# Softmax-collect phase: the opening score reorder, its transposes and the first forward scan cut into two pieces, and the closing copy of exponentials shared between Vector and Scalar

A Trainium2 kernel in raw Bass, reviewed for correctness before it was run.

## The reference

~~~python
import numpy as np
import jax
import jax.numpy as jnp
def _softmax(x, axis=-1):
    return jax.nn.softmax(x, axis=axis)
def _gelu(x):
    return jax.nn.gelu(x, approximate=True)
def _silu(x):
    return jax.nn.silu(x)
def _sigmoid(x):
    return jax.nn.sigmoid(x)
def _layernorm(x, axis=-1, eps=1e-05):
    m = jnp.mean(x, axis=axis, keepdims=True)
    v = jnp.var(x, axis=axis, keepdims=True)
    return (x - m) / jnp.sqrt(v + eps)
def _scatter_add(tgt, idx, src, axis=0):
    return tgt.at[idx].add(src)
def _segment_sum(src, seg, n):
    return jax.ops.segment_sum(src, seg, n)
kernel_name = 'mk_gnn_resnorm_d1_gnn_r8_e66906'
def setup_inputs(seed: int=0):
    np.random.seed(seed)
    _w = jnp.asarray
    def _rec_inputs():
        import jax
        import jax.numpy as jnp
        _gk = jax.random.key(seed)
        x = -6.415e-05 + 1 * jax.random.normal(jax.random.fold_in(_gk, 1), (2500, 512), jnp.float32)
        src = jax.random.randint(jax.random.fold_in(_gk, 2), (40000,), 0, 2500, jnp.int32)
        dst = jax.random.randint(jax.random.fold_in(_gk, 3), (40000,), 0, 2500, jnp.int32)
        _o = jnp.argsort(dst, stable=True)
        src = src[_o]
        dst = dst[_o]
        edge_type_10 = jax.random.randint(jax.random.fold_in(_gk, 12), (40000,), 0, 10, jnp.int32)
        edge_weight = 0.000747931 + 0.998196 * jax.random.normal(jax.random.fold_in(_gk, 13), (40000,), jnp.float32)
        return (x, src, dst, edge_type_10, edge_weight)
    x, src, dst, edge_type_10, edge_weight = _rec_inputs()
    def _L0_gnn_setup():
        import jax, jax.numpy as jnp
        import numpy as np
        N, E, H, D, C, L = (2500, 40000, 8, 64, 512, 2)
        def layer_norm(x, g, b, eps=1e-05):
            mu = x.mean(-1, keepdims=True)
            var = ((x - mu) ** 2).mean(-1, keepdims=True)
            return (x - mu) / jnp.sqrt(var + eps) * g + b
        key = jax.random.key(seed)
        ks = jax.random.split(key, 14)
        s = 0.02
        x = jax.random.normal(ks[0], (N, C), jnp.float32)
        edge_index = jax.random.randint(ks[1], (2, E), 0, N, jnp.int32)
        edge_type = jax.random.randint(ks[2], (E,), 0, 10, jnp.int32)
        edge_repre = jax.random.normal(ks[3], (E,), jnp.float32)
        Wq = jax.random.normal(ks[4], (L, C, C), jnp.float32) * s
        Wk = jax.random.normal(ks[5], (L, C, C), jnp.float32) * s
        Wv = jax.random.normal(ks[6], (L, C, C), jnp.float32) * s
        Ws = jax.random.normal(ks[7], (L, C, C), jnp.float32) * s
        bq = jnp.zeros((L, C), jnp.float32)
        bk = jnp.zeros((L, C), jnp.float32)
        bv = jnp.zeros((L, C), jnp.float32)
        bs = jnp.zeros((L, C), jnp.float32)
        W1 = jax.random.normal(ks[8], (C, 2 * C), jnp.float32) * s
        b1 = jnp.zeros((2 * C,), jnp.float32)
        W2 = jax.random.normal(ks[9], (2 * C, C), jnp.float32) * s
        b2 = jnp.zeros((C,), jnp.float32)
        ln_g = jnp.ones((C,), jnp.float32)
        ln_b = jnp.zeros((C,), jnp.float32)
        return {'x': x, 'edge_index': edge_index, 'edge_type': edge_type, 'edge_repre': edge_repre, 'Wq': Wq, 'bq': bq, 'Wk': Wk, 'bk': bk, 'Wv': Wv, 'bv': bv, 'Ws': Ws, 'bs': bs, 'W1': W1, 'b1': b1, 'W2': W2, 'b2': b2, 'ln_g': ln_g, 'ln_b': ln_b}
    _L0_gnn_all = _L0_gnn_setup()
    _L0_gnn_in = {k: v for k, v in _L0_gnn_all.items() if k in ('Wq', 'bq', 'Wk', 'bk', 'Wv', 'bv', 'Ws', 'bs', 'W1', 'b1', 'W2', 'b2', 'ln_g', 'ln_b')}
    del _L0_gnn_all
    return {'x': x, 'src': src, 'dst': dst, 'edge_type_10': edge_type_10, 'edge_weight': edge_weight, 'L0_gnn_Wq': _L0_gnn_in['Wq'], 'L0_gnn_bq': _L0_gnn_in['bq'], 'L0_gnn_Wk': _L0_gnn_in['Wk'], 'L0_gnn_bk': _L0_gnn_in['bk'], 'L0_gnn_Wv': _L0_gnn_in['Wv'], 'L0_gnn_bv': _L0_gnn_in['bv'], 'L0_gnn_Ws': _L0_gnn_in['Ws'], 'L0_gnn_bs': _L0_gnn_in['bs'], 'L0_gnn_W1': _L0_gnn_in['W1'], 'L0_gnn_b1': _L0_gnn_in['b1'], 'L0_gnn_W2': _L0_gnn_in['W2'], 'L0_gnn_b2': _L0_gnn_in['b2'], 'L0_gnn_ln_g': _L0_gnn_in['ln_g'], 'L0_gnn_ln_b': _L0_gnn_in['ln_b']}
def reference(x, src, dst, edge_type_10, edge_weight, L0_gnn_Wq, L0_gnn_bq, L0_gnn_Wk, L0_gnn_bk, L0_gnn_Wv, L0_gnn_bv, L0_gnn_Ws, L0_gnn_bs, L0_gnn_W1, L0_gnn_b1, L0_gnn_W2, L0_gnn_b2, L0_gnn_ln_g, L0_gnn_ln_b):
    import jax
    import jax.numpy as jnp
    def _L0_gnn_ref(x, edge_index, edge_type, edge_repre, Wq, bq, Wk, bk, Wv, bv, Ws, bs, W1, b1, W2, b2, ln_g, ln_b):
        import jax, jax.numpy as jnp
        import numpy as np
        N, E, H, D, C, L = (2500, 40000, 8, 64, 512, 2)
        def layer_norm(x, g, b, eps=1e-05):
            mu = x.mean(-1, keepdims=True)
            var = ((x - mu) ** 2).mean(-1, keepdims=True)
            return (x - mu) / jnp.sqrt(var + eps) * g + b
        src, dst = (edge_index[0], edge_index[1])
        enc = x
        scale = 1.0 / jnp.sqrt(jnp.float32(D))
        for l in range(L):
            q = (x @ Wq[l] + bq[l]).reshape(N, H, D)
            k = (x @ Wk[l] + bk[l]).reshape(N, H, D)
            v = (x @ Wv[l] + bv[l]).reshape(N, H, D)
            a = (q[dst] * k[src]).sum(-1) * scale
            amax = jax.ops.segment_max(a, dst, num_segments=N)
            amax = jnp.where(jnp.isfinite(amax), amax, 0.0)
            e = jnp.exp(a - amax[dst])
            denom = jax.ops.segment_sum(e, dst, num_segments=N)
            alpha = e / (denom[dst] + 1e-16)
            agg = jax.ops.segment_sum(alpha[:, :, None] * v[src], dst, num_segments=N).reshape(N, C)
            x = agg + (x @ Ws[l] + bs[l]) + enc
        x = layer_norm(x, ln_g, ln_b)
        x = jax.nn.relu(x @ W1 + b1) @ W2 + b2 + x
        x = layer_norm(x, ln_g, ln_b)
        return x + enc
    edge_index = jnp.stack([src, dst])
    x = _layernorm(x + _L0_gnn_ref(x, edge_index, edge_type_10, edge_weight, L0_gnn_Wq, L0_gnn_bq, L0_gnn_Wk, L0_gnn_bk, L0_gnn_Wv, L0_gnn_bv, L0_gnn_Ws, L0_gnn_bs, L0_gnn_W1, L0_gnn_b1, L0_gnn_W2, L0_gnn_b2, L0_gnn_ln_g, L0_gnn_ln_b), axis=-1)
    return x
_drawn_inputs = setup_inputs
def setup_inputs(seed=0):
    import zlib
    import numpy as np
    out = dict(_drawn_inputs(seed))
    spreads = {'L0_gnn_bq': (0.0, 0.8),
     'L0_gnn_bk': (0.0, 0.8),
     'L0_gnn_bv': (0.0, 0.1),
     'L0_gnn_bs': (0.0, 0.1),
     'L0_gnn_b1': (0.0, 0.542),
     'L0_gnn_b2': (0.0, 0.1),
     'L0_gnn_ln_g': (1.0, 0.2),
     'L0_gnn_ln_b': (0.0, 0.1)}
    factors = {'L0_gnn_Wq': 5.039, 'L0_gnn_Wk': 4.929}
    for name, (base, spread) in spreads.items():
        noise = np.random.default_rng([zlib.crc32(name.encode()), seed]).standard_normal(out[name].shape)
        drawn = base * np.exp(spread * noise) if base else spread * noise
        out[name] = jnp.asarray(drawn.astype(out[name].dtype))
    for name, factor in factors.items():
        out[name] = (out[name] * factor).astype(out[name].dtype)
    return out
~~~

## The kernel before

This version passed the check below.

Parts that the change does not touch are left out, as marked.

~~~python
import concourse.bass as bass
from concourse import mybir
from contextlib import ExitStack
F32 = mybir.dt.float32
F32R = mybir.dt.float32r
U8 = mybir.dt.uint8
I32 = mybir.dt.int32
ALU = mybir.AluOpType
ACT = mybir.ActivationFunctionType
AX = mybir.AxisListType
P = 128
NODES, EDGES, C, HEADS, LAYERS = 2500, 40000, 512, 8, 2
HID = 2 * C
D = C // HEADS
KC = C // P
FC = HID // P
BLOCKS = -(-NODES // P)
ROWS = BLOCKS * P
TPS = 2
SE = TPS * P
EDGE_ROWS = -(-EDGES // SE)
STEPS = EDGE_ROWS + BLOCKS - 1
TILES = STEPS * TPS
STEP_GROUPS = 2
TABLE = STEP_GROUPS * P
CHUNKS = P // HEADS
CT = TILES // CHUNKS
SLOTS = CT * P
HALF = 8
BODY = 2 * HALF
LISTED = STEPS + HALF
RING, V_RING = HALF, BODY
PRODS = 2
EVS, SUMS = 4, 2
HOT_STEPS, HOTS = 2, 4
PAIR = HOT_STEPS * SE
AGG = C + HEADS
DVE_HEADS1, DVE_HEADS2 = 4, 5
LAST_HEADS1 = 5
XS = 4
LOCALS = 4
BIASES = 4
KEY_BIAS = slice(96, 98)
NONE = 255
OUTS = 3
SIDE = 3 * KC + 1
PER_STEP = -(-OUTS * SIDE // HALF)
BIG = 1e30
PAD_DST = 1 << 20
EPS = 1e-5
assert STEPS % BODY == 0 and TILES % CHUNKS == 0 and STEPS + HALF <= TABLE
Q_BY = 6
# ... lines 53 to 55 left out
class Phase:
    def __init__(self, nc, stack, tag):
        self.nc, self.stack, self.tag, self.sems = nc, stack, tag, []
    def sb(self, name, shape, dt=F32):
        return self.stack.enter_context(self.nc.sbuf_tensor(f"{self.tag}_{name}", shape, dt))
    def ps(self, name, shape):
        return self.stack.enter_context(self.nc.psum_tensor(f"{self.tag}_{name}", shape, F32))
    def sem(self, name):
        self.sems.append(self.nc.alloc_semaphore(f"{self.tag}_{name}"))
# ... lines 65 to 103 left out
def first_keys(nc, k):
    with ExitStack() as stack:
        ph = Phase(nc, stack, "keys0")
        KS = 4
# ... lines 108 to 145 left out
        QUART = 512 // P
        QUARTS = -(-CT // QUART)
# ... lines 148 to 166 left out
        TABLES_AT, KEYS_AT, ENDS_AT = 11, 13, 16
# ... lines 168 to 173 left out
        with nc.Block() as block:
            @block.sync
            def _(sp):
# ... lines 177 to 211 left out
                for u in range(KS):
                    sp.wait_ge(k_stored[u], 16 * (BLOCKS // KS))
                sp.wait_ge(rows_put, 16 * len(bias_rows))
                sp.wait_ge(local_out, 16 * STEP_GROUPS)
                sp.wait_ge(fresh_out, 16)
# ... lines 217 to 231 left out
            def _(pe):
                def turn(b):
# ... lines 234 to 237 left out
                    for c in range(KC):
                        last = nc.tensor.transpose(xt_ps[u][:, c * P:(c + 1) * P], x[:, at, c * P:(c + 1) * P], k.ident[:])
                    last.then_inc(turned, 1)
                def turn_tables():
                    pe.wait_ge(edges_cast, 2)
# ... lines 243 to 263 left out
                def turn_ends():
                    pe.wait_ge(keys_copied, QUARTS)
                    nc.tensor.matmul(key_ps[0:1, 0, 0:P], key_s[:, 0:1], k.ident[:], start=True, stop=True)
                    nc.tensor.matmul(key_ps[0:1, 0, P:2 * P], key_s[:, SLOTS - 1:SLOTS], k.ident[:],
# ... lines 268 to 279 left out
                for b in range(1, BLOCKS):
# ... lines 281 to 286 left out
                    if b == 1:
                        pe.wait_ge(counted, 1)
                        nc.tensor.matmul(small[:, 0:BLOCKS + 1], k.ones[:], count[:], start=True, stop=True).then_inc(summed, 1)
                    if b == TABLES_AT:
                        turn_tables()
# ... lines 292 to 296 left out
            def _(act):
                def load_x(b):
                    act.dma_start(x[:, b % XS, :], k.x[b * P:(b + 1) * P, :]).then_inc(x_in[b % XS], 16)
                def high_part(b):
                    act.wait_ge(turned, b + 1)
                    if b >= XS:
                        act.wait_ge(product, b - XS + 1)
                        act.wait_ge(xt_stored[b % XS], 16 * (b // XS))
                    nc.scalar.activation(flat_xt(b, 0), xt_ps[b % 2][:], ACT.Copy).then_inc(hi_ready, 1)
                def weight_high(i):
                    act.wait_ge(raw_in[i], 16)
                    nc.scalar.activation(split_at[i][0][:], raw[:, i % 2], ACT.Copy).then_inc(w_hi, 1)
                def copy_keys(n):
                    at = slice(n * QUART * P, min((n + 1) * QUART, CT) * P)
                    act.wait_ge(keys_turned, n + 1)
                    nc.scalar.copy(key_s[:, at], key_ps[:, n % 2, 0:at.stop - at.start]).then_inc(keys_copied, 1)
                def take_sources():
                    act.wait_ge(tables_turned, 1)
# ... lines 315 to 322 left out
                for i in range(2):
                    act.wait_ge(k_raw_in[i], 16)
                    nc.scalar.activation(w_k[0][:, half(i)], raw[:, 0, half(i)], ACT.Copy).then_inc(k_hi, 1)
                high_part(1)
                weight_high(1)
                act.wait_ge(rows_in, 16 * len(bias_rows))
                for i in range(len(bias_rows)):
                    at = slice(32 * i, 32 * i + 1)
# ... lines 331 to 346 left out
            def _(dve):
# ... lines 348 to 361 left out
                def low_rows():
# ... lines 363 to 366 left out
                    last.then_inc(rows_split, 1)
                def count_below(first, stop):
                    for b in range(first, stop):
                        last = v.tensor_scalar(below[:, b, :], dst_f[:], float(b * P), 0.0, ALU.is_lt, ALU.add,
# ... lines 371 to 449 left out
                def spread_keys():
                    v.tensor_copy(key8, by_chunk.unsqueeze(3).to_broadcast([P, CT, CHUNKS, HEADS])).then_inc(keys_ready, 1)
                def mark_starts():
                    dve.wait_ge(keys_copied, QUARTS)
                    v.memset(fresh[:, 0:1], 0.0)
                    v.memset(fresh[:, SLOTS:SLOTS + 1], 0.0)
                    link(v.tensor_tensor(fresh[:, 1:SLOTS], key_s[:, 1:SLOTS], key_s[:, 0:SLOTS - 1], ALU.not_equal))
                def scale_starts():
                    v.tensor_scalar(fresh[:, 1:SLOTS], fresh[:, 1:SLOTS], -BIG, None, ALU.mult).then_inc(fresh_known, 1)
                def link_chunks():
                    dve.wait_ge(ends_turned, 1)
# ... lines 461 to 546 left out
def score(nc, k, layer):
    with ExitStack() as stack:
# ... lines 549 to 558 left out
        if later:
            with ExitStack() as early:
                early.enter_context(nc.sbuf_tensor("score_pad", [P, BLOCKS * 2 * C - 2 * KC * C], F32))
                w_raw = early.enter_context(nc.sbuf_tensor("score_w_raw", [P, 2, KC, C], F32))
# ... lines 563 to 585 left out
        LOOPS = STEPS // BODY
        FULL = (BLOCKS - 1) // 2
        PAIRS = HALF // HOT_STEPS
        assert FULL * 2 + 1 == BLOCKS - 1 and LOOPS == FULL + 2
        with nc.Block() as block:
            @block.gpsimd
            def _(pool):
                gather_rows(nc, k, pool, k.k_d, rows, k.src_t[:].rearrange("p s t -> p (s t)"), index, 1, first_index,
                            lambda half, turn, times: pool.wait_ge(index_ready, half + 1), asked, k.k_in, [multiplied])
            @block.sync
            def _(sp):
# ... lines 597 to 784 left out
            def _(act):
                def q_hi(place):
                    act.wait_ge(q_product, place + 1)
                    nc.scalar.activation(q_at(place, 0), new_q[:], ACT.Copy).then_inc(q_high, 1)
                def take_v(half):
                    act.wait_ge(v_product, half + 1)
                    act.wait_ge(v_stored, 16 * (half + 1))
                    nc.scalar.activation(v_out[:], new_v[:], ACT.Copy).then_inc(v_done, 1)
                def keep(half, h, heads):
                    act.wait_ge(act_summed, HALF * half + (HALF + PRODS))
# ... lines 795 to 798 left out
                if later:
                    for i in range(2):
                        act.wait_ge(w_raw_in[i], 16)
                        nc.scalar.activation(split_at[i][0][:], w_raw[:, i], ACT.Copy).then_inc(w_hi, 1)
                def body(it, sides, heads):
                    for s in range(BODY):
# ... lines 805 to 826 left out
def soften_collect(nc, k, layer):
    more = layer + 1 < LAYERS
    with ExitStack() as stack:
# ... lines 830 to 835 left out
        TURNS = 2 * V_RING // HALF
# ... lines 837 to 842 left out
        block_up, order_up = ph.sb("block_up", [1, STEPS], I32), ph.sb("order_up", [1, BLOCKS], I32)
        inv = ph.sb("inv", [P, HEADS])
        with ExitStack() as early:
            fresh, fwd, bwd = (early.enter_context(nc.sbuf_tensor(f"coll{layer}_{n}", [P, w], F32))
                               for n, w in (("fresh", SLOTS + 1), ("fwd", SLOTS), ("bwd", SLOTS)))
        if more:
            w_k = [ph.sb(f"w_k_{part}", [P, KC, C], F32R) for part in ("hi", "lo")]
            with ExitStack() as once:
                raw = once.enter_context(nc.sbuf_tensor("coll_raw", [P, 2, KC // 2, C], F32))
                rows_raw = once.enter_context(nc.sbuf_tensor("coll_rows_raw", [BIASES, C], F32))
                rows_hi, rows_lo = (once.enter_context(nc.sbuf_tensor(f"coll_rows_{part}", [BIASES, C], F32R)) for part in ("hi", "lo"))
            xt = ph.sb("xt", [P, 2, 2, KC, P], F32R)
            x, skip = ph.sb("x", [P, C]), ph.sb("skip", [P, C])
            k_out = ph.sb("k_out", [P, 2, C])
            flat_xt = lambda u, part: xt[:, u, part].rearrange("p c n -> p (c n)")
            half_rows = lambda i: slice(i * KC // 2, (i + 1) * KC // 2)
            matrices, split_at = (k.Wk, k.Wq), (w_k, k.wq)
            bias_rows = (k.bq, k.bv, k.bs, k.bk)
        banks = ph.ps("banks", [P, 8, 512])
        flat_banks = banks[:].rearrange("p b n -> p (b n)")
        big, small, cols = flat_banks[:, 0:6 * 512], banks[:, 6, 0:2 * P], banks[:, 6, 2 * P:2 * P + 2]
        sums = [banks[:, 2 * i:2 * i + 2, 0:AGG // 2] for i in range(SUMS)]
        out_ps, xt_ps = [banks[:, 4, :], banks[:, 5, :]], banks[:, 6, :]
        e_ps = banks[:, 7, 0:2 * HALF * TPS * DVE_HEADS2].rearrange("p (u t h) -> p u t h", u=2, h=DVE_HEADS2)
        iota_ps = banks[:, 7, 512 - P:512]
        sorted_out, turned = ph.sem("sorted_out"), ph.sem("turned")
        ends_ready, ends_turned = ph.sem("ends_ready"), ph.sem("ends_turned")
        carry_ready, carry_turned = ph.sem("carry_ready"), ph.sem("carry_turned")
        max_known = ph.sem("max_known")
        less_max, raised, back, steps = ph.sem("less_max"), ph.sem("raised"), ph.sem("back"), ph.sem("steps")
        e_known, cleared, fresh_in = ph.sem("e_known"), ph.sem("cleared"), ph.sem("fresh_in")
        gathered_before = layer * STEPS // V_RING
        sources_turned, first_index = ph.sem("sources_turned"), ph.sem("first_index")
        index_in = [ph.sem(f"index_in{i}") for i in range(TURNS)]
        asked = ph.sem("asked")
        tables_up = ph.sem("tables_up")
        hot_ready, ev_dve, ev_act = ph.sem("hot_ready"), ph.sem("ev_dve"), ph.sem("ev_act")
        summed, added = ph.sem("summed"), ph.sem("added")
        e_taken, e_placed = ph.sem("e_taken"), ph.sem("e_placed")
        if more:
            raw_in = [ph.sem("raw_in0"), ph.sem("raw_in1")]
            w_hi, w_lo = ph.sem("w_hi"), ph.sem("w_lo")
            rows_in, rows_high, rows_split, rows_put = (ph.sem(n) for n in ("rows_in", "rows_high", "rows_split", "rows_put"))
            skip_in, x_steps, x_ready, x_turned = (ph.sem(n) for n in ("skip_in", "x_steps", "x_ready", "x_turned"))
            hi_ready, lo_ready, product, k_taken = (ph.sem(n) for n in ("hi_ready", "lo_ready", "product", "k_taken"))
            xt_stored, k_stored = ([ph.sem(f"{n}{u}") for u in range(2)] for n in ("xt_stored", "k_stored"))
        LOOPS = STEPS // BODY
        HALVES = STEPS // HALF
        READY = 3
        assert all(-(-STEPS * (j + 1) // (BLOCKS * HALF)) <= j + READY for j in range(BLOCKS - 1)) and HALVES == BLOCKS - 1 + READY
        FIRST = READY // 2 + 1
        scores = k.edge[:].rearrange("p (c g) h -> p g c h", g=CT)
        e_up = k.edge[:, ::-1, :].rearrange("p (c g) h -> p g c h", g=CT)
        flat = lambda x: x[:].rearrange("p h c -> p (h c)")
        flip = lambda x: x[:, ::-1]
        QUART = 4
        QUARTS = -(-CT // QUART)
        back_bank = lambda n: big[:, n % 4 * 512:(n % 4 + 1) * 512]
        def wait_from(eng, sem, count):
            if not isinstance(count, int) or count > 0:
                eng.wait_ge(sem, count)
        def node_block(eng, j):
            return eng.value_load(order_up[0:1, bass.ds(j, 1)], min_val=0, max_val=BLOCKS - 1)
        with nc.Block() as block:
            @block.gpsimd
            def _(pool):
                nc.gpsimd.tensor_copy(src_up[:], flip(k.src_t[:, 0:STEPS].rearrange("p s t -> p (s t)"))).then_inc(sources_turned, 1)
                pool.wait_ge(sources_turned, 1)
                gather_rows(nc, k, pool, k.v_d, rows, src_up[:], index, TURNS - 1, first_index,
                            lambda half, turn, times: pool.wait_ge(index_in[turn], 16 * (times + 1)), asked, k.v_in, [ev_dve, ev_act])
            @block.sync
            def _(sp):
# ... lines 915 to 924 left out
                def first_node(j):
                    return sp.snap(node_block(sp, j) * P)
                def load_skip(j):
                    node = first_node(j)
# ... lines 929 to 945 left out
                    load_skip(half - 2)
                for turn in range(TURNS - 1):
                    sp.sem_inc(index_in[turn], 16)
                sp.wait_ge(first_index, 1)
                load(TURNS - 1, TURNS - 1)
                if not more:
                    with sp.Fori(1, HALVES // TURNS) as it:
                        for turn in range(TURNS):
                            load_when_free(TURNS * it + turn, turn)
                    for half in range(HALVES // TURNS * TURNS, HALVES):
                        load_when_free(half, half % TURNS)
                else:
                    sp.wait_ge(e_known, QUARTS)
                    for i in range(2):
                        load_raw(0, i)
                    for i, b in enumerate(bias_rows):
                        sp.dma_start(rows_raw[i:i + 1, :], b[layer + 1:layer + 2, :]).then_inc(rows_in, 16)
                    for i in range(2):
                        sp.wait_ge(w_lo, i + 1)
                        load_raw(1, i)
                    sp.wait_ge(rows_split, 1)
                    for i in range(BIASES):
                        for part, at in ((rows_hi, 32 * i), (rows_lo, 32 * i + 1)):
                            sp.dma_start(k.bias[at:at + 1, :].bitcast(F32), part[i:i + 1, :].bitcast(F32)).then_inc(rows_put, 16)
                    load_when_free(4, 0)
# ... lines 971 to 980 left out
                    for half in range(16, HALVES):
                        blocks_in(half, half % 4)
                    store_xt(BLOCKS - 2, (BLOCKS - 2) % 2)
                    store_k(BLOCKS - 3, (BLOCKS - 3) % 2)
                    store_xt(BLOCKS - 1, (BLOCKS - 1) % 2)
                    store_k(BLOCKS - 2, (BLOCKS - 2) % 2)
                    store_k(BLOCKS - 1, (BLOCKS - 1) % 2)
                    for u in range(2):
                        sp.wait_ge(xt_stored[u], 16 * (BLOCKS // 2))
                        sp.wait_ge(k_stored[u], 16 * (BLOCKS // 2))
            @block.tensor
            def _(pe):
                pe.wait_ge(sorted_out, 1)
                for g in range(CT):
                    last = nc.tensor.transpose(big[:, g * P:(g + 1) * P], fwd[:, g * P:(g + 1) * P], k.ident[:])
                last.then_inc(turned, 1)
                pe.wait_ge(ends_ready, 1)
                nc.tensor.matmul(small[0:1, 0:P], fwd[:, SLOTS - 1:SLOTS], k.ident[:], start=True, stop=True)
                nc.tensor.matmul(small[0:1, P:2 * P], bwd[:, 0:1], k.ident[:], start=True, stop=True).then_inc(ends_turned, 1)
                pe.wait_ge(carry_ready, 1)
                for i in range(2):
                    last = nc.tensor.matmul(cols[:, i:i + 1], carry_ch[i][:].rearrange("p c h -> p (c h)"),
                                            k.ones[0:1, 0:1], start=True, stop=True)
                last.then_inc(carry_turned, 1)
                for n, g in enumerate(range(0, CT, QUART)):
                    pe.wait_ge(raised, n + 1)
                    if n >= 4:
                        pe.wait_ge(e_known, n - 3)
                    for i in range(g, min(g + QUART, CT)):
                        last = nc.tensor.transpose(back_bank(n)[:, (i - g) * P:(i - g + 1) * P], bwd[:, i * P:(i + 1) * P], k.ident[:])
                    last.then_inc(back, 1)
                def turn(j):
                    pe.wait_ge(x_ready, j + 1)
                    pe.wait_ge(lo_ready, j + 1)
                    for c in range(KC):
                        last = nc.tensor.transpose(xt_ps[:, c * P:(c + 1) * P], x[:, c * P:(c + 1) * P], k.ident[:])
                    last.then_inc(x_turned, 1)
                def key_product(j, u, items):
                    for i in items:
                        if i == 0:
                            pe.wait_ge(lo_ready, j + 2)
                            wait_from(pe, k_taken, j - 1)
                        c, m = (KC, 0) if i == SIDE - 1 else (i // 3, i % 3)
                        last = side_product(nc, out_ps[u], xt[:, u], w_k, k.bias[KEY_BIAS, :], k.ones[KEY_BIAS, :].bitcast(F32R), c, m)
                        if i == SIDE - 1:
                            last.then_inc(product, 1)
                def body(it, turns, products):
                    for s in range(BODY):
# ... lines 1029 to 1042 left out
                        if products[h]:
                            key_product(2 * it + h - 4, h, range(2 * (s % HALF), min(2 * (s % HALF) + 2, SIDE)))
                        if turns[h] and s % HALF == 5:
                            turn(2 * it + h - READY)
                if not more:
                    with pe.Fori(0, LOOPS) as it:
                        body(it, (False, False), (False, False))
                else:
                    body(0, (False, False), (False, False))
                    body(1, (False, True), (False, False))
                    body(2, (True, True), (True, True))
                    with pe.Fori(3, LOOPS) as it:
                        body(it, (True, True), (True, True))
                    key_product(BLOCKS - 2, 0, range(SIDE))
                    turn(BLOCKS - 1)
                    key_product(BLOCKS - 1, 1, range(SIDE))
            @block.vector
            def _(dve):
                dve.sem_inc(ev_dve, V_RING)
                link = chain(dve, steps)
                v = nc.vector
                scan = lambda out, flags, data, first: v.tensor_tensor_scan(out, flags, data, first, ALU.add, ALU.max)
                before, after = fresh[:, 0:SLOTS], fresh[:, 1:SLOTS + 1]
                v.tensor_copy(fwd[:].rearrange("p (g c h) -> p g c h", g=CT, h=HEADS), scores).then_inc(sorted_out, 1)
                for t in seeds:
                    v.memset(t[:], -BIG)
                v.memset(local_up[:, TILES:LISTED * TPS], float(NONE))
                v.tensor_copy(local_up[:, 0:TILES], flip(k.local_t[:, 0:STEPS].rearrange("p s t -> p (s t)")))
                v.tensor_copy(order_up[:], flip(k.order_row[:]))
                v.tensor_copy(block_up[:], flip(k.block_row[0:1, 0:STEPS])).then_inc(tables_up, 1)
                link(v.tensor_copy(iota_ps, k.iota_row[:]))
                dve.wait_ge(turned, 1)
                dve.wait_ge(fresh_in, 16)
                link(scan(fwd[:], before, big[:, 0:SLOTS], -BIG))
                scan(flip(bwd), flip(after), flip(big[:, 0:SLOTS]), -BIG).then_inc(ends_ready, 1)
                dve.wait_ge(ends_turned, 1)
                a, b = slice(1, CHUNKS), slice(0, CHUNKS - 1)
                last_f = small[0:1, 0:P].rearrange("p (c h) -> p h c", h=HEADS)
                first_b = small[0:1, P:2 * P].rearrange("p (c h) -> p h c", h=HEADS)
                link(v.tensor_tensor(seeds[0][:, :, a], last_f[:, :, b], k.seed_f[:, :, a], ALU.add))
                link(v.tensor_tensor(seeds[1][:, :, b], first_b[:, :, a], k.seed_b[:, :, b], ALU.add))
                link(scan(flat(carry[0]), flat(k.link_f), flat(seeds[0]), -BIG))
                link(scan(flip(flat(carry[1])), flip(flat(k.link_b)), flip(flat(seeds[1])), -BIG))
                v.tensor_copy(carry_ch[0][:], carry[0][:].rearrange("p h c -> p c h"))
                v.tensor_copy(carry_ch[1][:], carry[1][:].rearrange("p h c -> p c h")).then_inc(carry_ready, 1)
                dve.wait_ge(carry_turned, 1)
                link(v.tensor_copy(carry_col[:], cols[:, 0:2]))
                link(scan(fwd[:], before, big[:, 0:SLOTS], carry_col[:, 0:1]))
                link(scan(flip(bwd), flip(after), flip(big[:, 0:SLOTS]), carry_col[:, 1:2]))
                quarters = [slice(g * P, min(g + QUART, CT) * P) for g in range(0, CT, QUART)]
                for n in range(QUARTS + 1):
                    if n < QUARTS:
                        at = quarters[n]
                        v.tensor_tensor(fwd[:, at], fwd[:, at], bwd[:, at], ALU.max).then_inc(max_known, 1)
                    if n > 0:
                        at = quarters[n - 1]
                        dve.wait_ge(max_known, n)
                        v.tensor_tensor(fwd[:, at], big[:, at], fwd[:, at], ALU.subtract).then_inc(less_max, 1)
                def one_hot(pair, slot, free):
                    if free is not None:
# ... lines 1103 to 1136 left out
                def assemble(j, own, part):
                    sums_at, total = (block_sums(own)[:, at] for at in (slice(0, C), slice(C, AGG)))
                    if part == 0:
                        v.tensor_scalar(inv[:], total, 1e-16, None, ALU.add).then_inc(x_steps, 1)
                        dve.wait_ge(x_steps, 3 * j + 1)
                        v.reciprocal(inv[:], inv[:]).then_inc(x_steps, 1)
                    elif part == 1:
                        dve.wait_ge(x_steps, 3 * j + 2)
                        wait_from(dve, x_turned, j)
                        v.tensor_tensor(x[:].rearrange("p (h d) -> p h d", h=HEADS), sums_at.rearrange("p (h d) -> p h d", h=HEADS),
                                        inv[:].unsqueeze(2).to_broadcast([P, HEADS, D]), ALU.mult).then_inc(x_steps, 1)
                    else:
                        dve.wait_ge(x_steps, 3 * j + 3)
                        dve.wait_ge(skip_in, 16 * (j + 1))
                        v.tensor_tensor(x[:], x[:], skip[:], ALU.add).then_inc(x_ready, 1)
                def low_part(j, u):
                    dve.wait_ge(hi_ready, j + 1)
                    v.tensor_tensor(flat_xt(u, 1), xt_ps, flat_xt(u, 0).bitcast(F32), ALU.subtract).then_inc(lo_ready, 1)
                dve.sem_inc(summed, EVS)
                dve.sem_inc(added, SUMS)
                if more:
                    dve.sem_inc(lo_ready, 1)
                dve.wait_ge(tables_up, 1)
                dve.wait_ge(less_max, QUARTS)
                one_hot(0, 0, None)
                one_hot(1, 1, None)
                dve.wait_ge(cleared, 1)
                dve.wait_ge(e_known, QUARTS)
                place_e(0, 0)
                weigh(0, 0, 1, 0)
                weigh(1, 1, 1, 0)
                for pair in range(2, HOTS - 1):
                    one_hot(pair, pair, None)
                def body(it, last, blocks, weights):
                    for s in range(BODY):
                        n = BODY * it + s
                        h, at = s // HALF, s % HALF
                        if not (last and s >= BODY - 2):
                            weigh(n + 2, (s + 2) % BODY, it + (s + 2) // V_RING + 1, 2 * it + (s + 2) // HALF)
                        add(n, s)
# ... lines 1177 to 1195 left out
                if not more:
                    with dve.Fori(0, LOOPS - 1) as it:
                        body(it, False, (False, False), False)
                    body(LOOPS - 1, True, (False, False), False)
                else:
                    body(0, False, (False, False), True)
                    body(1, False, (False, True), False)
                    with dve.Fori(2, LOOPS - 1) as it:
                        body(it, False, (True, True), False)
                    body(LOOPS - 1, True, (True, True), False)
                    j = BLOCKS - 1
                    dve.wait_ge(added, STEPS + SUMS)
                    own = node_block(dve, j)
                    for part in range(3):
                        assemble(j, own, part)
                    low_part(j, 1)
            @block.scalar
            def _(act):
                act.sem_inc(ev_act, V_RING)
                nc.scalar.activation(k.work[:], k.ones[:, 0:1].to_broadcast([P, BLOCKS * AGG]), ACT.Copy, scale=0.0
                                     ).then_inc(cleared, 1)
                for n in range(QUARTS + 1):
                    if n < QUARTS:
                        at = slice(n * QUART * P, min((n + 1) * QUART, CT) * P)
                        act.wait_ge(less_max, n + 1)
                        nc.scalar.activation(bwd[:, at], fwd[:, at], ACT.Exp, scale=float(D) ** -0.5).then_inc(raised, 1)
                    if n > 0:
                        g = (n - 1) * QUART
                        m = min(QUART, CT - g)
                        act.wait_ge(back, n)
                        nc.scalar.activation(e_up[:, g:g + m],
                                             back_bank(n - 1)[:, 0:m * P].rearrange("p (g c h) -> p g c h", g=m, h=HEADS),
                                             ACT.Copy).then_inc(e_known, 1)
                def take_e(half, u):
                    at = bass.ds(half * (HALF * TPS), HALF * TPS)
                    nc.scalar.copy(e_now[:, u], k.edge[:, at, :]).then_inc(e_taken, 1)
                def weight_high(m, i):
                    act.wait_ge(raw_in[i], 16 * (m + 1))
                    nc.scalar.activation(split_at[m][0][:, half_rows(i)], raw[:, i], ACT.Copy).then_inc(w_hi, 1)
                def rows_up():
                    act.wait_ge(rows_in, 16 * BIASES)
                    nc.scalar.activation(rows_hi[:], rows_raw[:], ACT.Copy).then_inc(rows_high, 1)
                def high_part(j, u, stored):
                    act.wait_ge(x_turned, j + 1)
                    wait_from(act, product, j - 1)
                    wait_from(act, xt_stored[u], stored)
                    nc.scalar.activation(flat_xt(u, 0), xt_ps, ACT.Copy).then_inc(hi_ready, 1)
                def take_k(j, u, stored):
                    act.wait_ge(product, j + 1)
                    wait_from(act, k_stored[u], stored)
                    nc.scalar.activation(k_out[:, u, :], out_ps[u], ACT.Copy).then_inc(k_taken, 1)
                def body(it, last, highs, takes, weights):
                    for s in range(BODY):
# ... lines 1249 to 1253 left out
                        act.wait_ge(summed, n + 1)
                        nc.scalar.activation(ev[:, s % EVS, :, C:AGG], e_now[:, h, at * TPS:(at + 1) * TPS, :], ACT.Copy)
                        act.wait_ge(k.v_in[s % V_RING], 16 * TPS * (it + (gathered_before + 1)))
                        for t in range(TPS):
                            for head in range(DVE_HEADS2, HEADS):
                                cut = slice(head * D, (head + 1) * D)
                                mult = nc.scalar.activation(ev[:, s % EVS, t, cut], rows[:, s % V_RING, t, cut], ACT.Copy,
                                                            scale=e_now[:, h, at * TPS + t, head:head + 1])
                        mult.then_inc(ev_act, 1)
                        if at == 4 and not (last and h == 1):
                            take_e(half + 1, 1 - h)
                        if weights and at in (1, 3):
                            weight_high(h, at // 2)
                        if weights and s == 5:
                            rows_up()
                        if highs[h] and at == 0:
                            high_part(half - 4, h, 16 * (it - 2))
                        if takes[h] and at == 2:
                            take_k(half - 5, 1 - h, 16 * (it - 3 + h))
                act.wait_ge(e_known, QUARTS)
                take_e(0, 0)
                none = (False, False)
                if not more:
                    with act.Fori(0, LOOPS - 1) as it:
                        body(it, False, none, none, False)
                    body(LOOPS - 1, True, none, none, False)
                else:
                    body(0, False, none, none, True)
                    body(1, False, none, none, False)
                    body(2, False, (True, True), (False, True), False)
                    body(3, False, (True, True), (True, True), False)
                    with act.Fori(4, LOOPS - 1) as it:
# ... lines 1286 to 1296 left out
def finish(nc, k):
    GB = 4
    GROUPS = BLOCKS // GB
    GN = GB * P
    ZS = 4
    with ExitStack() as stack:
# ... lines 1303 to 1320 left out
        PIECES = 4
        with ExitStack() as early:
            raw_t = early.enter_context(nc.sbuf_tensor("mlp_raw", [P, PIECES, KC, C], F32))
# ... lines 1324 to 1342 left out
        with nc.Block() as block:
# ... lines 1344 to 1384 left out
            def _(pool):
                def y_plus_b2(g):
                    for i in range(GB):
                        pool.wait_ge(turned, GB * g + i + 1)
                        nc.gpsimd.tensor_tensor(y[:, g % 2, i, :], y[:, g % 2, i, :], b2[:], ALU.add).then_inc(y_b2, 1)
                def h_low(g):
# ... lines 1391 to 1546 left out
            def _(act):
# ... lines 1548 to 1552 left out
                def y_high(g, blocks):
                    for i in blocks:
                        act.wait_ge(turned, GB * g + i + 1)
                        nc.scalar.activation(yt_hi[:, :, i * P:(i + 1) * P], yt_ps[i % 2][:].rearrange("p (c n) -> p c n", c=KC),
                                             ACT.Copy).then_inc(y_hi, 1)
                def h_high(g, f):
                    n = FC * g + f
# ... lines 1560 to 1564 left out
                def weight_high(i):
                    act.wait_ge(raw_in[i], 16)
                    nc.scalar.activation(split[i][0], raw[i], ACT.Copy).then_inc(w_hi, 1)
                root(y_scale, y_mean_var)
                weight_high(0)
# ... lines 1570 to 1592 left out
            def _(pe):
                def turn(g, i):
# ... lines 1595 to 1598 left out
                    for c in range(KC):
                        last = nc.tensor.transpose(yt_ps[i % 2][:, c * P:(c + 1) * P],
                                                   y[:, g % 2, i, c * P:(c + 1) * P], k.ident[:])
                    last.then_inc(turned, 1)
                def hidden_pair(f, half):
                    at = slice(half * 2 * P, (half + 1) * 2 * P)
# ... lines 1605 to 1607 left out
                def hidden(g):
# ... lines 1609 to 1617 left out
                    for f in range(2 if g == 0 else 0, FC):
# ... lines 1619 to 1623 left out
                        split_product(nc, h_ps[f % 2][:], lambda c: w1[0][:, c, f * P:(f + 1) * P],
                                      lambda c: w1[1][:, c, f * P:(f + 1) * P], lambda c: yt_hi[:, c, :],
                                      lambda c: yt_lo[:, c, :], range(KC)).then_inc(h_product, 1)
                def result(g, i):
                    b = GB * g + i
# ... lines 1629 to 1649 left out
def graph_attention(nc, x, src, dst, Wq, bq, Wk, bk, Wv, bv, Ws, bs, W1, b1, W2, b2, ln_g, ln_b, out):
# ... lines 1651 to 1654 left out
    k.k_d, k.v_d = (nc.dram_tensor(n, [ROWS, C], F32).ap() for n in ("k_rows", "v_rows"))
    k.skip_d = [nc.dram_tensor(f"skip_rows{layer}", [ROWS, C], F32).ap() for layer in range(LAYERS)]
    k.fresh_d = nc.dram_tensor("segment_starts", [P, SLOTS + 1], F32).ap()
    k.xt_d = nc.dram_tensor("x_turned", [ROWS, 2 * C], F32).ap()
    k.local_d = nc.dram_tensor("local_dst", [TABLE * SE], U8).ap()
# ... lines 1660 to 1688 left out
_WEIGHTS = ["Wq", "bq", "Wk", "bk", "Wv", "bv", "Ws", "bs", "W1", "b1", "W2", "b2", "ln_g", "ln_b"]
def kernel(**inputs):
# ... lines 1691 to 1703 left out
    args = {n: nc.dram_tensor(f"in_{n}", a.shape, mybir.dt.from_np(a.dtype), kind="ExternalInput").ap()
            for n, a in arrays.items()}
    out = nc.dram_tensor("out_0", (NODES, C), F32, kind="ExternalOutput").ap()
# ... lines 1707 to 1710 left out
~~~

## The change

The change shortens the serial head of `soften_collect`. Vector and Scalar each reorder half of the edge scores into `fwd`. Tensor transposes each half as it arrives, and the forward segment-max scan starts on the first half, with its last column seeding the second. At the other end, Vector takes the last two of six quarters of the copy from PSUM back to `k.edge`, while Scalar does the first four.

~~~diff
--- before.py
+++ after.py
@@ -864,13 +864,14 @@
         sums = [banks[:, 2 * i:2 * i + 2, 0:AGG // 2] for i in range(SUMS)]
         out_ps, xt_ps = [banks[:, 4, :], banks[:, 5, :]], banks[:, 6, :]
         e_ps = banks[:, 7, 0:2 * HALF * TPS * DVE_HEADS2].rearrange("p (u t h) -> p u t h", u=2, h=DVE_HEADS2)
         iota_ps = banks[:, 7, 512 - P:512]
-        sorted_out, turned = ph.sem("sorted_out"), ph.sem("turned")
+        sorted_first, sorted_rest, turned = ph.sem("sorted_first"), ph.sem("sorted_rest"), ph.sem("turned")
         ends_ready, ends_turned = ph.sem("ends_ready"), ph.sem("ends_turned")
         carry_ready, carry_turned = ph.sem("carry_ready"), ph.sem("carry_turned")
         max_known = ph.sem("max_known")
         less_max, raised, back, steps = ph.sem("less_max"), ph.sem("raised"), ph.sem("back"), ph.sem("steps")
+        e_by_dve = ph.sem("e_by_dve")
         e_known, cleared, fresh_in = ph.sem("e_known"), ph.sem("cleared"), ph.sem("fresh_in")
         gathered_before = layer * STEPS // V_RING
         sources_turned, first_index = ph.sem("sources_turned"), ph.sem("first_index")
         index_in = [ph.sem(f"index_in{i}") for i in range(TURNS)]
@@ -891,13 +892,21 @@
         READY = 3
         assert all(-(-STEPS * (j + 1) // (BLOCKS * HALF)) <= j + READY for j in range(BLOCKS - 1)) and HALVES == BLOCKS - 1 + READY
         FIRST = READY // 2 + 1
         scores = k.edge[:].rearrange("p (c g) h -> p g c h", g=CT)
+        pieces = (range(CT // 2), range(CT // 2, CT))
+        by_piece = lambda i: fwd[:, pieces[i].start * P:pieces[i].stop * P]
+        in_order = lambda i: (by_piece(i).rearrange("p (g c h) -> p g c h", g=len(pieces[i]), h=HEADS),
+                              scores[:, pieces[i].start:pieces[i].stop])
         e_up = k.edge[:, ::-1, :].rearrange("p (c g) h -> p g c h", g=CT)
         flat = lambda x: x[:].rearrange("p h c -> p (h c)")
         flip = lambda x: x[:, ::-1]
         QUART = 4
         QUARTS = -(-CT // QUART)
+        BY_DVE = 2
+        def back_quarter(n):
+            g, m = n * QUART, min(QUART, CT - n * QUART)
+            return e_up[:, g:g + m], back_bank(n)[:, 0:m * P].rearrange("p (g c h) -> p g c h", g=m, h=HEADS)
         back_bank = lambda n: big[:, n % 4 * 512:(n % 4 + 1) * 512]
         def wait_from(eng, sem, count):
             if not isinstance(count, int) or count > 0:
                 eng.wait_ge(sem, count)
@@ -954,9 +963,10 @@
                             load_when_free(TURNS * it + turn, turn)
                     for half in range(HALVES // TURNS * TURNS, HALVES):
                         load_when_free(half, half % TURNS)
                 else:
-                    sp.wait_ge(e_known, QUARTS)
+                    sp.wait_ge(e_known, QUARTS - BY_DVE)
+                    sp.wait_ge(e_by_dve, BY_DVE)
                     for i in range(2):
                         load_raw(0, i)
                     for i, b in enumerate(bias_rows):
                         sp.dma_start(rows_raw[i:i + 1, :], b[layer + 1:layer + 2, :]).then_inc(rows_in, 16)
@@ -989,12 +999,13 @@
                         sp.wait_ge(xt_stored[u], 16 * (BLOCKS // 2))
                         sp.wait_ge(k_stored[u], 16 * (BLOCKS // 2))
             @block.tensor
             def _(pe):
-                pe.wait_ge(sorted_out, 1)
-                for g in range(CT):
-                    last = nc.tensor.transpose(big[:, g * P:(g + 1) * P], fwd[:, g * P:(g + 1) * P], k.ident[:])
-                last.then_inc(turned, 1)
+                for piece, sorted_out in zip(pieces, (sorted_first, sorted_rest)):
+                    pe.wait_ge(sorted_out, 1)
+                    for g in piece:
+                        last = nc.tensor.transpose(big[:, g * P:(g + 1) * P], fwd[:, g * P:(g + 1) * P], k.ident[:])
+                    last.then_inc(turned, 1)
                 pe.wait_ge(ends_ready, 1)
                 nc.tensor.matmul(small[0:1, 0:P], fwd[:, SLOTS - 1:SLOTS], k.ident[:], start=True, stop=True)
                 nc.tensor.matmul(small[0:1, P:2 * P], bwd[:, 0:1], k.ident[:], start=True, stop=True).then_inc(ends_turned, 1)
                 pe.wait_ge(carry_ready, 1)
@@ -1062,19 +1073,22 @@
                 link = chain(dve, steps)
                 v = nc.vector
                 scan = lambda out, flags, data, first: v.tensor_tensor_scan(out, flags, data, first, ALU.add, ALU.max)
                 before, after = fresh[:, 0:SLOTS], fresh[:, 1:SLOTS + 1]
-                v.tensor_copy(fwd[:].rearrange("p (g c h) -> p g c h", g=CT, h=HEADS), scores).then_inc(sorted_out, 1)
+                v.tensor_copy(*in_order(0)).then_inc(sorted_first, 1)
                 for t in seeds:
                     v.memset(t[:], -BIG)
                 v.memset(local_up[:, TILES:LISTED * TPS], float(NONE))
                 v.tensor_copy(local_up[:, 0:TILES], flip(k.local_t[:, 0:STEPS].rearrange("p s t -> p (s t)")))
                 v.tensor_copy(order_up[:], flip(k.order_row[:]))
                 v.tensor_copy(block_up[:], flip(k.block_row[0:1, 0:STEPS])).then_inc(tables_up, 1)
                 link(v.tensor_copy(iota_ps, k.iota_row[:]))
-                dve.wait_ge(turned, 1)
                 dve.wait_ge(fresh_in, 16)
-                link(scan(fwd[:], before, big[:, 0:SLOTS], -BIG))
+                for i, piece in enumerate(pieces):
+                    dve.wait_ge(turned, i + 1)
+                    at = slice(piece.start * P, piece.stop * P)
+                    first = -BIG if i == 0 else fwd[:, at.start - 1:at.start]
+                    link(scan(fwd[:, at], before[:, at], big[:, at], first))
                 scan(flip(bwd), flip(after), flip(big[:, 0:SLOTS]), -BIG).then_inc(ends_ready, 1)
                 dve.wait_ge(ends_turned, 1)
                 a, b = slice(1, CHUNKS), slice(0, CHUNKS - 1)
                 last_f = small[0:1, 0:P].rearrange("p (c h) -> p h c", h=HEADS)
@@ -1159,10 +1173,14 @@
                 dve.wait_ge(tables_up, 1)
                 dve.wait_ge(less_max, QUARTS)
                 one_hot(0, 0, None)
                 one_hot(1, 1, None)
+                for n in range(QUARTS - BY_DVE, QUARTS):
+                    dve.wait_ge(back, n + 1)
+                    v.tensor_copy(*back_quarter(n)).then_inc(e_by_dve, 1)
                 dve.wait_ge(cleared, 1)
-                dve.wait_ge(e_known, QUARTS)
+                dve.wait_ge(e_known, QUARTS - BY_DVE)
+                dve.wait_ge(e_by_dve, BY_DVE)
                 place_e(0, 0)
                 weigh(0, 0, 1, 0)
                 weigh(1, 1, 1, 0)
                 for pair in range(2, HOTS - 1):
@@ -1211,22 +1229,19 @@
                     low_part(j, 1)
             @block.scalar
             def _(act):
                 act.sem_inc(ev_act, V_RING)
+                nc.scalar.copy(*in_order(1)).then_inc(sorted_rest, 1)
                 nc.scalar.activation(k.work[:], k.ones[:, 0:1].to_broadcast([P, BLOCKS * AGG]), ACT.Copy, scale=0.0
                                      ).then_inc(cleared, 1)
                 for n in range(QUARTS + 1):
                     if n < QUARTS:
                         at = slice(n * QUART * P, min((n + 1) * QUART, CT) * P)
                         act.wait_ge(less_max, n + 1)
                         nc.scalar.activation(bwd[:, at], fwd[:, at], ACT.Exp, scale=float(D) ** -0.5).then_inc(raised, 1)
-                    if n > 0:
-                        g = (n - 1) * QUART
-                        m = min(QUART, CT - g)
+                    if 0 < n <= QUARTS - BY_DVE:
                         act.wait_ge(back, n)
-                        nc.scalar.activation(e_up[:, g:g + m],
-                                             back_bank(n - 1)[:, 0:m * P].rearrange("p (g c h) -> p g c h", g=m, h=HEADS),
-                                             ACT.Copy).then_inc(e_known, 1)
+                        nc.scalar.copy(*back_quarter(n - 1)).then_inc(e_known, 1)
                 def take_e(half, u):
                     at = bass.ds(half * (HALF * TPS), HALF * TPS)
                     nc.scalar.copy(e_now[:, u], k.edge[:, at, :]).then_inc(e_taken, 1)
                 def weight_high(m, i):
@@ -1269,9 +1284,10 @@
                         if highs[h] and at == 0:
                             high_part(half - 4, h, 16 * (it - 2))
                         if takes[h] and at == 2:
                             take_k(half - 5, 1 - h, 16 * (it - 3 + h))
-                act.wait_ge(e_known, QUARTS)
+                act.wait_ge(e_known, QUARTS - BY_DVE)
+                act.wait_ge(e_by_dve, BY_DVE)
                 take_e(0, 0)
                 none = (False, False)
                 if not more:
                     with act.Fori(0, LOOPS - 1) as it:
~~~

## The check

The check is the build for the chip, then a run in the instruction-level simulator with its race detector on. The run must end, and the outputs must be finite and agree with the reference within bounds. The ways it can end:

A. it passes
B. a data race: two accesses to the same memory (SBUF, PSUM or DRAM) that nothing orders, a PSUM bank conflict among them
C. a semaphore race: a wait that different increments can meet, or an increment or clear that is not ordered with a wait and can change what the wait sees
D. deadlock or hang: instructions wait on each other for ever, whether the build finds the cycle, the simulator stops, or the run times out
E. NaN or inf turns up in an output or on the way
F. wrong values: finite, but they differ from the reference by more than the check allows
G. a read of memory that was never written or still holds another tile's data, or an access out of bounds
H. the build refuses the kernel: no space, an operand or instruction that the hardware rules do not allow, or a check of the builder such as low-precision accumulation
I. the chip stops the program with an error

## The review, before the run

Sizes: BLOCKS = 20, STEPS = 157 + 19 = 176, TILES = 352, CT = 22, SLOTS = 2816, QUARTS = 6. `big` is banks 0 to 5, four 128-column groups to a bank. `pieces` is groups 0–10 and 11–21, or columns 0–1407 and 1408–2815.

**PSUM banks in the split scan (least trust).** 1408 / 512 = 2.75, so the cut falls inside bank 2. Groups 8, 9 and 10 of the first piece and group 11 of the second share that bank.
- Tensor increments `turned` after group 10. It then waits only on `sorted_rest` before writing group 11 to bank 2, columns 384–511.
- Vector passes `dve.wait_ge(turned, i + 1)` at 1 and runs `scan(fwd[:, at], before[:, at], big[:, at], first)` over columns 0–1407. That read includes bank 2, columns 0–383.
- `sorted_rest` comes from Scalar's first compute instruction, which depends on nothing Vector does. No edge runs from the first scan to Tensor's second piece, nor from the group-11 transpose to the first scan.

The bytes are disjoint, but both accesses cover all 128 partitions of one bank. The Trainium skill's PSUM page says a Tensor write and a Vector access to one bank and quadrant collide even at different columns, and must be guarded by bank. The old code waited for all 22 transposes before scanning. Elsewhere the visible code keeps to whole banks: `back_bank`, `sums`, `out_ps`. A cut at group 12 would have ended on a bank edge. The overlap occurs in both layers.

**Closing copy, banks.** Quarters 4 and 5 return through `back_bank` 0 and 1. Tensor waits for `e_known` 1 and 2 before writing them, and Scalar still supplies 4. Vector reads bank 0 after `back` 5 and bank 1 after `back` 6, while Scalar may still read bank 3. These are whole, separate banks. Later `sums` matmuls need Scalar's weighted rows, and Scalar first waits on both `e_known` and `e_by_dve`. Safe.

**Counts.** `e_known` ends at QUARTS − BY_DVE = 4 and `e_by_dve` at 2. The sync, Vector and Scalar waits all use those numbers. `turned` reaches 2 from Tensor alone. `sorted_first` and `sorted_rest` each get one increment. No semaphore here has two incrementing engines.

**Deadlock.** Scalar at n = 5 still raises quarter 5 and skips the copy; at n = 6 it does nothing. Tensor's quarters 4 and 5 need `raised` 5 and 6 and `e_known` 1 and 2, all reachable. Vector has issued every subtraction before it waits on `back`. No cycle.

**`fwd` in SBUF.** The first scan overwrites columns 0–1407 after their transposes finish. Tensor is then reading only columns from 1408 up. The seed `fwd[:, 1407:1408]` is ordered by `link`, and a [P, 1] initial value was already used with `carry_col`. Scalar's half reaches the second scan through `sorted_rest` and `turned` 2. Safe.

**`k.edge`.** Both reorder reads precede every `e_up` write, through `turned`, the scans and `less_max`. Scalar and Vector write disjoint groups, 0–15 and 16–21. `take_e` waits for both. Safe.

**Reused SBUF.** `raw` may overlay `fwd` and `bwd`. The sync queue waits for all six quarters, so every transpose reading `bwd` has finished. Safe.

**Shapes.** `in_order` gives [P, 11, 16, 8] on both sides. `back_quarter(5)` has m = 2 and 256 columns. Reversed and four-dimensional patterns were already in use. `back_quarter` names `back_bank` before its assignment but is called later. Two more semaphores are affordable.

**Numerics.** Seeding the second scan with the first's last output repeats the original recurrence exactly. The copies stay fp32.

The remaining doubt is whether the race detector judges PSUM by bank or only by bytes. By bytes nothing here overlaps.

A 0.27, B 0.63, C 0.02, D 0.02, E 0.01, F 0.01, G 0.01, H 0.02, I 0.01

Forecast: B

## The result

The version failed with a data race.

~~~text
PsumBankConflict: PSUM bank conflict (core 0): DVE READ(coll0_banks) and the earlier PE WRITE(coll0_banks) both use PSUM bank 2, partitions 0-31, and nothing orders them: the earlier instruction is PE instruction #1857 and engine DVE is only synchronized with PE instructions through #1856. Two engines may not access one 2048-byte PSUM bank within the same 32-partition quadrant at the same time, reads included and whether or not their bytes overlap (here partitions 0-127 on PE and 0-127 on DVE): the bank is one single-ported RAM per partition and the hardware does not arbitrate. On trn2 the NEFF runs to completion and NRT reports TRAINIUM_NC_ERROR_TYPE_PSUM_COLLISION (NRT_EXEC_COMPLETED_WITH_ERR, code 1004), a colliding read can return corrupted data and a colliding Activation or DVE write is mostly dropped; measured for every pairing of a PE write, an Activation read or write and a DVE read or write in one block, clean across quadrants and across banks. Order the two with a semaphore wait, or put them on different banks. (neuron-cc's scheduler fences such pairs, in a pass concourse does not run; Tile serializes the accesses to each PSUM bank.)
Prior Instruction I-6311 :  PE Matmult wait:S[coll0_sorted_rest]>=1 out=[dt.float32@coll0_banks_set+1408:[[4096, 128], [1, 128]]] in=[dt.float32@all_ident_set:[[128, 128], [1, 128]], dt.float32@coll0_fwd_set+1408:[[2816, 128], [1, 128]]] start_tensor_calc=True stop_tensor_calc=True is_transpose=True tile_size=(128, 128) tile_position=(0, 0) 
Current Instruction I-7077 : DVE TensorScalarPtr wait:S[coll0_turned]>=1 out=[dt.float32@coll0_fwd_set:[[2816, 128], [1, 1408]]] in=[dt.float32@coll0_fresh_set:[[2817, 128], [1, 1408]], -1000000000000000000000000000000, dt.float32@coll0_banks_set:[[4096, 128], [1, 1408]]] op0=AluOpType.add reverse0=False op1=AluOpType.max reverse1=False apply_transpose=False is_tensor_scalar_addr=False is_scalar_tensor_tensor=True is_tensor_tensor_scan=True negate_second_output=False  update:S[coll0_steps]++1
~~~

## The repair

A later version passed the same check. Against the failing version:

~~~diff
--- before.py
+++ after.py
@@ -887,26 +887,26 @@
             skip_in, x_steps, x_ready, x_turned = (ph.sem(n) for n in ("skip_in", "x_steps", "x_ready", "x_turned"))
             hi_ready, lo_ready, product, k_taken = (ph.sem(n) for n in ("hi_ready", "lo_ready", "product", "k_taken"))
             xt_stored, k_stored = ([ph.sem(f"{n}{u}") for u in range(2)] for n in ("xt_stored", "k_stored"))
         LOOPS = STEPS // BODY
         HALVES = STEPS // HALF
         READY = 3
         assert all(-(-STEPS * (j + 1) // (BLOCKS * HALF)) <= j + READY for j in range(BLOCKS - 1)) and HALVES == BLOCKS - 1 + READY
         FIRST = READY // 2 + 1
         scores = k.edge[:].rearrange("p (c g) h -> p g c h", g=CT)
-        pieces = (range(CT // 2), range(CT // 2, CT))
+        QUART = 4
+        pieces = (range(3 * QUART), range(3 * QUART, CT))
         by_piece = lambda i: fwd[:, pieces[i].start * P:pieces[i].stop * P]
         in_order = lambda i: (by_piece(i).rearrange("p (g c h) -> p g c h", g=len(pieces[i]), h=HEADS),
                               scores[:, pieces[i].start:pieces[i].stop])
         e_up = k.edge[:, ::-1, :].rearrange("p (c g) h -> p g c h", g=CT)
         flat = lambda x: x[:].rearrange("p h c -> p (h c)")
         flip = lambda x: x[:, ::-1]
-        QUART = 4
         QUARTS = -(-CT // QUART)
         BY_DVE = 2
         def back_quarter(n):
             g, m = n * QUART, min(QUART, CT - n * QUART)
             return e_up[:, g:g + m], back_bank(n)[:, 0:m * P].rearrange("p (g c h) -> p g c h", g=m, h=HEADS)
         back_bank = lambda n: big[:, n % 4 * 512:(n % 4 + 1) * 512]
         def wait_from(eng, sem, count):
             if not isinstance(count, int) or count > 0:
                 eng.wait_ge(sem, count)
~~~

## Which parts matter

Each of these was run through the same check:

- only the part of the repair at lines 896 to 896 (from `pieces = (range(CT // 2), range(CT // 2, CT))`) of the failing version: passed the check

## Why

`big` is banks 0 to 5 of `banks`, with 512 fp32 columns in each bank. One transpose group is P = 128 columns, so a bank holds four groups. CT is 22, and the changed line `pieces = (range(CT // 2), range(CT // 2, CT))` cuts after group 10, at column 11 · 128 = 1408. Bank 2 spans columns 1024 to 1535, so it holds groups 8 to 10 of the first piece and group 11 of the second.

The order of events follows from two loops. In the Tensor loop, the transpose of group 10 carries `last.then_inc(turned, 1)`. The loop then meets `pe.wait_ge(sorted_out, 1)`, where `sorted_out` is now `sorted_rest`, and writes group 11. `sorted_rest` is raised by Scalar's `nc.scalar.copy(*in_order(1)).then_inc(sorted_rest, 1)`, which does not depend on any Vector work in this block.

In the Vector loop, `dve.wait_ge(turned, i + 1)` at i = 0 is met by group 10. The scan `link(scan(fwd[:, at], before[:, at], big[:, at], first))` then reads columns 0 to 1407. Its last 384 columns are in bank 2. Nothing makes Tensor wait for that scan, and nothing makes the scan wait for group 11.

The tool message shows this pair. The earlier instruction is the Tensor write at `coll0_banks_set+1408`, which waits on `coll0_sorted_rest`; it is group 11. The current one is the Vector scan of 1408 columns, which waits on `coll0_turned` at 1. That "engine DVE is only synchronized with PE instructions through #1856" fits the `turned` increment sitting on the last transpose of the first piece, one before #1857. The bytes are disjoint; the conflict is over the bank. The version before did one `dve.wait_ge(turned, 1)` behind all 22 transposes, so no Tensor write was open while Vector scanned.

The repair is the new cut, `pieces = (range(3 * QUART), range(3 * QUART, CT))`. The first piece is now groups 0 to 11, columns 0 to 1535, which is exactly banks 0 to 2. The second is columns 1536 to 2815, in banks 3 to 5. `by_piece`, `in_order`, the Tensor loop, the scan slices and the seed column all derive from `pieces`, so they move with it. The first scan and the second group of transposes still run unordered, but they no longer share a bank. This cures the fault by separating the banks, and keeps the intended overlap.

The run of parts decides which lines matter. The hunk at line 896 alone passed. That hunk brings in `QUART = 4` above the new cut, because the new line uses the name. Deleting the later `QUART = 4` only removes a duplicate. The other parts of the change, among them Vector's two closing quarters and the `e_known` and `e_by_dve` counts, were left as they were and passed.

Another cure would be to keep the cut at 11 and make Tensor's second piece wait for the first scan; that is not run and would give up the overlap. The message names layer 0 (`coll0`) and reports the conflict at partitions 0 to 31, while giving 0 to 127 for both accesses. The same code builds layer 1, and both operands cover 128 partitions, so the same pair exists there, but the output shows one report only.

## On a chip

Yes, if the scan and the group-11 transpose meet in time: the tool message and the Trainium skill's PSUM page both say that the hardware does not arbitrate such a pair, that the run finishes with status 1004, and that the colliding reads can return wrong data. Here the scan could then put wrong maxima into `fwd`. Whether the two instructions would in fact overlap on a given run is not shown.

## The review in hindsight

The review was right, and the deciding step was dividing the cut by the bank size: "1408 / 512 = 2.75, so the cut falls inside bank 2". It then named the two instructions the tool later printed, showed that neither waits for the other, and named a cut at group 12, which is the repair.

There are two small flaws. It closed with "The remaining doubt is whether the race detector judges PSUM by bank or only by bytes" and left a chance of 0.27 on passing; the tool judges by bank and quadrant.

It also wrote "Elsewhere the visible code keeps to whole banks", which is too broad. `small` and `cols` share bank 6, and `e_ps` and `iota_ps` share bank 7. Where two engines use one of those banks, ordering has to keep them apart, not separation. This did not affect the forecast.

## What to carry to other kernels

When one wait over a PSUM region is split so that a reader can start on the first part while Tensor fills the rest, count the cut in fp32 columns from a bank's start and divide it by 512. If the result is not a whole number, the reader and the writer share a bank, and disjoint columns do not help. Either move the cut to a bank edge, which passed here, or order the two engines. Halving a count of tiles, as in `CT // 2`, says nothing about where the banks end.
